# A change to a kernel

A Trainium2 kernel in raw Bass. Each change is traced through the code before it is run; then its result is given, and at the end why.

## The inputs

From the reference program:

~~~python
kernel_name = 'mk_recurrent_d1_jaxref_r8_d6ab42'
_drawn_inputs = setup_inputs
def setup_inputs(seed: int=0):
    np.random.seed(seed)
    _w = jnp.asarray
    def _L0_attn_setup():
        import jax, jax.numpy as jnp
        import numpy as np
        B, L, D, DIN, S, R, K = (2, 128, 128, 256, 16, 64, 4)
        key = jax.random.key(seed)
        ks = jax.random.split(key, 8)
        f = lambda k, sh, sc: jax.random.normal(k, sh, jnp.float32) * sc
        return {'x': f(ks[0], (B, L, D), 1.0), 'norm_w': jnp.ones((D,), jnp.float32), 'W_in': f(ks[1], (D, 2 * DIN), D ** (-0.5)), 'conv_w': f(ks[2], (DIN, 1, K), 0.5), 'conv_b': jnp.zeros((DIN,), jnp.float32), 'W_x': f(ks[3], (DIN, R + 2 * S), DIN ** (-0.5)), 'W_dt': f(ks[4], (R, DIN), R ** (-0.5)), 'b_dt': f(ks[5], (DIN,), 0.1), 'A_log': jnp.log(jnp.broadcast_to(jnp.arange(1, S + 1, dtype=jnp.float32), (DIN, S))), 'D_skip': jnp.ones((DIN,), jnp.float32), 'W_out': f(ks[6], (DIN, D), DIN ** (-0.5))}
    _L0_attn_in = _L0_attn_setup()
    def _L0_ffn_setup():
        import jax, jax.numpy as jnp
        import numpy as np
        E = 8
        D = 128
        H = 256
        TOP_K = 2
        key = jax.random.key(seed)
        k_x, k_g, k_w1, k_w2 = jax.random.split(key, 4)
        B, S = (4, 256)
        inp = {'input': jax.random.normal(k_x, (B, S, D), dtype=jnp.float32), 'Wg': jax.random.normal(k_g, (D, E), dtype=jnp.float32) * 0.02, 'W1': jax.random.normal(k_w1, (E, D, H), dtype=jnp.float32) * 0.02, 'b1': jnp.zeros((E, H), dtype=jnp.float32), 'W2': jax.random.normal(k_w2, (E, H, D), dtype=jnp.float32) * 0.02, 'b2': jnp.zeros((E, D), dtype=jnp.float32)}
        return inp
    _L0_ffn_in = _L0_ffn_setup()
    _d = {'L0_attn_x': _L0_attn_in['x'], 'L0_attn_norm_w': _L0_attn_in['norm_w'], 'L0_attn_W_in': _L0_attn_in['W_in'], 'L0_attn_conv_w': _L0_attn_in['conv_w'], 'L0_attn_conv_b': _L0_attn_in['conv_b'], 'L0_attn_W_x': _L0_attn_in['W_x'], 'L0_attn_W_dt': _L0_attn_in['W_dt'], 'L0_attn_b_dt': _L0_attn_in['b_dt'], 'L0_attn_A_log': _L0_attn_in['A_log'], 'L0_attn_D_skip': _L0_attn_in['D_skip'], 'L0_attn_W_out': _L0_attn_in['W_out'], 'L0_ffn_Wg': _L0_ffn_in['Wg'], 'L0_ffn_W1': _L0_ffn_in['W1'], 'L0_ffn_b1': _L0_ffn_in['b1'], 'L0_ffn_W2': _L0_ffn_in['W2'], 'L0_ffn_b2': _L0_ffn_in['b2']}
    _x0 = _d['L0_attn_x']
    _d['L0_attn_x'] = jax.random.normal(jax.random.fold_in(jax.random.key(seed), 1), (8, 256, 128), dtype=_x0.dtype)
    del _x0
    return _d
def setup_inputs(seed=0):
    import zlib
    import numpy as np
    out = dict(_drawn_inputs(seed))
    spreads = {'L0_attn_norm_w': (1.0, 0.6),
     'L0_attn_conv_b': (0.0, 0.8),
     'L0_attn_D_skip': (1.0, 0.6),
     'L0_ffn_b1': (0.0, 0.77),
     'L0_ffn_b2': (0.0, 0.1)}
    factors = {'L0_attn_W_dt': 4.717, 'L0_attn_b_dt': 8.0, 'L0_attn_A_log': 8.0}
    for name, (base, spread) in spreads.items():
        noise = np.random.default_rng([zlib.crc32(name.encode()), seed]).standard_normal(out[name].shape)
        drawn = base * np.exp(spread * noise) if base else spread * noise
        out[name] = jnp.asarray(drawn.astype(out[name].dtype))
    for name, factor in factors.items():
        out[name] = (out[name] * factor).astype(out[name].dtype)
    return out
~~~

## The kernel

This version passes the check below. Parts that the changes do not touch are left out, as marked.

~~~python
from contextlib import ExitStack
import concourse.bass as bass
from concourse import mybir
ALU = mybir.AluOpType
ACT = mybir.ActivationFunctionType
AX = mybir.AxisListType
F32 = mybir.dt.float32
BF16 = mybir.dt.bfloat16
U32 = mybir.dt.uint32
P = 128
BATCH, SEQ, D = 8, 256, 128
DIN, STATES, RANK, TAPS = 256, 16, 64, 4
EXPERTS, HID = 8, 256
EPS = 1e-5
TOK = BATCH * SEQ
CH = 512
BPC = CH // SEQ
TPC = CH // P
CHUNKS = TOK // CH
# ... lines 20 to 35 stand in the diff
    13: ["m2b", "m2a", "dt", "tn"], 15: ["v0", "v1"], 17: ["gl", "m3b"], 18: ["y2"], 19: ["y3"],
    20: ["m4a"], 22: ["m5a"], 23: ["m5b", "m4b"], 24: ["y4"], 26: ["m6a", "y5", "m7a"], 28: ["m6b", "m7b"],
    29: ["gs"], 31: ["gb"], 32: ["y6"], 35: ["y7"], 36: ["o"],
}
MIDDLE = {
    5: ["tr", "m0b"], 6: ["xc0<"], 7: ["z0", "xc0"], 10: ["xc1"], 11: ["z1"], 13: ["dt"], 15: ["v0", "v1"],
# ... lines 42 to 46 left out
LAST = {
    7: ["m0b", "m1a"], 8: ["m0a"], 11: ["m1b"], 15: ["y0", "m2a"], 16: ["y1"], 18: ["m2b"],
    20: ["m3b", "y2"], 22: ["m4b"], 23: ["m3a", "m4a"], 24: ["y3"], 26: ["m5b"], 27: ["y4"], 28: ["m5a"],
    30: ["y5", "m7b", "m6a"], 31: ["m7a"], 32: ["m6b"], 33: ["y6"], 34: ["y7"], 35: ["o"],
# ... lines 51 to 68 stand in the diff
AUX = 3
OWN = {"o"} | {f"y{e}" for e in range(EXPERTS)} | {f"m{e}{b}" for e in range(EXPERTS) for b in "ab"}
# ... lines 71 to 92 stand in the diff
    with ExitStack() as ctx:
        def sb(name, shape, dt=F32):
            return ctx.enter_context(nc.sbuf_tensor(name, shape, dt))
        def sem(name):
            return ctx.enter_context(nc.semaphore(name))
        x_sb = sb("x_sb", [P, CHUNKS, TPC, D])
        xn = sb("xn", [P, CHUNKS, TPC, D])
        acc = sb("acc", [P, 3, CH])
        s_sb = xn[:, :, :, :].rearrange("p c t d -> p c (t d)")
        xnT = sb("xnT", [P, 2, CH])
        xrT = sb("xrT", [P, BPC, PAD + SEQ])
        zr = sb("zr", [P, DB, CH])
# ... lines 105 to 126 stand in the diff
        w1 = sb("w1", [P, EXPERTS, HID])
        w2 = sb("w2", [P, EXPERTS, HB, D])
# ... lines 129 to 140 stand in the diff
        mv = sb("mv", [P, TILES, 2])
        ve = sb("ve", [P, TILES])
# ... lines 143 to 157 left out
        goh = sb("goh", [P, 2, TPC, EXPERTS])
# ... lines 159 to 177 stand in the diff
        setup = sem("setup")
        vec_t, vec_c, expA, negated = sem("vec_t"), sem("vec_c"), sem("expA"), sem("negated")
        ln_mv, ln_ve, ln_rstd, ln_xn = sem("ln_mv"), sem("ln_ve"), sem("ln_rstd"), sem("ln_xn")
        ln_st = sem("ln_st")
        rms_me, rms_r, rms_xr = sem("rms_me"), sem("rms_r"), sem("rms_xr")
        silu_done, sz_done = sem("silu_done"), sem("sz_done")
        abs_done = sem("abs_done")
# ... lines 185 to 206 stand in the diff
        order_a = [job for job in JOBS if not by_dve(*job)]
        order_v = [job for job in JOBS if by_dve(*job)]
        def bank_of(job, k):
            return px[JOBS.index((job, k)) % AUX]
        def wait_filled(eng, job, k):
            eng.wait_ge(filled, JOBS.index((job, k)) + 1)
        def wait_emptied(eng, job, k):
            if by_dve(job, k):
                eng.wait_ge(dve_emptied, order_v.index((job, k)) + 1)
            else:
                eng.wait_ge(act_emptied, order_a.index((job, k)) + 1)
        def wait_silu(eng, kind, k, b):
            if kind == "z":
                eng.wait_ge(sz_done, DB * k + b + 1)
            elif k == 0:
                eng.wait_ge(silu_first, 1) if b == 0 else wait_emptied(eng, "xc1", 0)
            else:
                eng.wait_ge(silu_done, DB * (k - 1) + b + 1)
# ... lines 225 to 227 left out
        def wait_added(eng, k, e):
            if e < 0:
                wait_emptied(eng, "gb", k)
            elif by_dve(f"y{e}", k):
                wait_emptied(eng, f"y{e}", k)
            else:
                eng.wait_ge(acc_added, pool_experts.index((k, e)) + 1)
        block = ctx.enter_context(nc.Block())
        @block.sync
        def _(sp):
# ... lines 238 to 244 stand in the diff
            sp.dma_start(wdt[0:RANK, :], W_dt[:, :]).then_inc(w_proj, 16)
            sp.dma_start(wg[:, :], Wg[:, :]).then_inc(w_proj, 16)
            sp.dma_start(x_sb[:, 1:CHUNKS], xv_dram[:, TPC:TILES, :].rearrange("p (c t) d -> p c t d", t=TPC))\
                .then_inc(x_rest, 16)
            sp.dma_start(w1[:, :, :], W1.rearrange("e d h -> d e h")).then_inc(w_moe, 16)
            sp.dma_start(w2[:, :, :, :], W2.rearrange("e (b p) d -> p e b d", p=P)).then_inc(w_moe, 16)
            sp.dma_start(wout[:, :, :], W_out.rearrange("(b p) n -> p b n", p=P)).then_inc(w_moe, 16)
# ... lines 252 to 319 stand in the diff
                t = slice(NORM[g].start, NORM[g].stop)
                pool.wait_ge(ln_mv, g + 1)
                pool.tensor_scalar(me[:, t], mv[:, t, 1], 1.0 + EPS, EPS * EPS, ALU.mult, ALU.add).then_inc(rms_me, 1)
                pool.tensor_scalar(ve[:, t], mv[:, t, 1], 1.0, EPS, ALU.mult, ALU.add).then_inc(ln_ve, 1)
# ... lines 324 to 327 left out
            def finish(c):
# ... lines 329 to 334 left out
            def add_expert(k, e):
                wait_added(pool, k, e - 1)
                wait_emptied(pool, f"y{e}", k)
                pool.tensor_tensor(acc[:, k % 3, :], acc[:, k % 3, :], ysc[:, :], ALU.add).then_inc(acc_added, 1)
            inverse_roots(0)
            inverse_roots(1)
            for n in range(END_SLOT + 2):
# ... lines 342 to 372 stand in the diff
                act.activation(acc[:, k % 3, :], acc[:, k % 3, :], ACT.Silu).then_inc(g_done, 1)
            def silu(k):
                act.preload_act_table_set("silu_and_others")
                if k == 1:
                    wait_all_emptied(act, ("z0", "z1"), 0)
# ... lines 378 to 384 stand in the diff
                    silu_of_experts(k - 2)
                act.preload_act_table_set("natural_log_exp_and_others")
            def log1p_exp(k, b):
                act.wait_ge(abs_done, DB * k + b + 1)
                act.activation(ev[:, b, :], ev[:, b, :], ACT.Exp, scale=-1.0).then_inc(e_done, 1)
# ... lines 390 to 392 left out
            def empty(job, k):
# ... lines 394 to 405 left out
                elif job in ("z0", "z1"):
                    b = int(job[1])
                    if k == 0:
                        ins = act.activation(sz[:, k, b], src[:, :], ACT.Copy)
                    else:
                        act.wait_ge(dt_done, DB * (k - 1) + b + 1)
                        ins = act.activation(zr[:, b, :], src[:, :], ACT.Copy)
                elif job in ("xc0", "xc1"):
                    b = int(job[2])
                    if k == 0:
                        ins = act.activation(xc[:, k, b], src[:, :], ACT.Silu, bias=cols[:, V_CB + b:V_CB + b + 1])
                    else:
# ... lines 418 to 430 stand in the diff
                        act.wait_ge(corr_done, DB * (k - 1) + b + 1)
                        act.wait_ge(dt_done, DB * (k - 1) + b + 1)
                    act.activation(ev[:, b, :], src[:, :], ACT.Abs, bias=cols[:, V_BDT + b:V_BDT + b + 1])\
# ... lines 434 to 436 left out
                    ins = act.activation(rl[:, b, :], src[:, :], ACT.Relu, bias=cols[:, V_BDT + b:V_BDT + b + 1])
                elif job == "gs":
                    ins = act.activation(sT[:, :], src[0:TPC * EXPERTS, 0:P], ACT.Copy)
# ... lines 440 to 460 left out
            def gate_e(k):
                wait_emptied(act, "gl", k)
                act.activation(gex[:, :, :], glc[:, :, :], ACT.Exp).then_inc(gate_exp, 1)
            for job in PRE_JOBS:
                empty(job, 0)
                if job == "xc0":
                    wait_emptied(act, "xc0", 0)
# ... lines 468 to 481 stand in the diff
                    gate_e(k)
                for k, _ in steps_at(n, "silu"):
                    silu(k)
                for job, k in SLOTS.get(n, []):
                    empty(job, k)
                for k, b in steps_at(n, "log1p"):
                    log1p_exp(k, b)
            silu_of_experts(CHUNKS - 1)
            assert order == order_a
# ... lines 491 to 499 stand in the diff
                    last = dve.bn_stats(st[:, i, :], x_sb[:, i // TPC, i % TPC, :])
                last.then_inc(ln_st, 1)
                dve.wait_ge(ln_st, g + 1)
                for i in NORM[g]:
                    last = dve.bn_aggr(mv[:, i, :], st[:, i, :])
                last.then_inc(ln_mv, 1)
            def normalise(k):
# ... lines 507 to 532 left out
            dve.wait_ge(vec_c, 1)
            dve.tensor_scalar(x0, src, cw[:, TAPS - 1:TAPS], cols[:, V_CB:V_CB + 1], ALU.mult, ALU.add)\
                .then_inc(conv_step, 1)
            for t in range(1, TAPS):
                dve.wait_ge(conv_step, t)
                ins = dve.scalar_tensor_tensor(x0[:, :, t:], src[:, :, 0:SEQ - t], cw[:, TAPS - 1 - t:TAPS - t],
# ... lines 539 to 559 stand in the diff
                    n[0] += 1
                    ins.then_inc(gate_step, 1)
                    dve.wait_ge(gate_step, n[0])
                src = bank_of("gl", k)[:, 0:TPC * EXPERTS].rearrange("p (t e) -> p t e", e=EXPERTS)
                wide = [P, TPC, EXPERTS]
                order.append(("gl", k))
# ... lines 566 to 597 left out
            def correction(k, b, i):
                if i == 0:
                    dve.wait_ge(e_done, DB * k + b + 1)
                    dve.tensor_scalar(corr[:, b, :], ev[:, b, :], 1.0, -1.0, ALU.add, ALU.add).then_inc(round_done, 1)
                    return
                dve.wait_ge(round_done, DB * k + b + 1)
                dve.tensor_tensor(corr[:, b, :], corr[:, b, :], ev[:, b, :], ALU.subtract).then_inc(corr_done, 1)
# ... lines 605 to 647 stand in the diff
                    return
                order.append((job, k))
                wait_filled(dve, job, k)
                if job == "o":
                    dve.tensor_tensor(s_sb[:, k, :], src[:, :], xn[:, k].rearrange("p t d -> p (t d)"),
                                      ALU.add).then_inc(dve_emptied, 1)
# ... lines 654 to 656 left out
                for i in range(TPC):
                    t = slice(i * D, (i + 1) * D)
                    last = dve.scalar_tensor_tensor(acc[:, k % 3, t], src[:, t], score[:, k % 2, i, e:e + 1],
                                                    acc[:, k % 3, t], ALU.mult, ALU.add)
# ... lines 661 to 687 stand in the diff
                    normalise(k)
# ... lines 689 to 700 stand in the diff
            k = CHUNKS - 1
            wait_emptied(dve, "o", k)
            dve.wait_ge(g_done, k + 1)
            dve.tensor_tensor(s_sb[:, k, :], s_sb[:, k, :], acc[:, k % 3, :], ALU.mult).then_inc(last_sg_done, 1)
            dve.wait_ge(last_sg_done, 1)
            dve.tensor_tensor(s_sb[:, k, :], s_sb[:, k, :], x_sb[:, k].rearrange("p t d -> p (t d)"),
                              ALU.add).then_inc(last_done, 1)
# ... lines 708 to 741 stand in the diff
                second = not started and (job, k) in STARTED
                j = JOBS.index((job, k))
                dst = px[j % AUX]
                if j >= AUX:
                    wait_emptied(pe, *JOBS[j - AUX])
                if job == "tn":
# ... lines 748 to 754 left out
                elif job in ("z0", "z1"):
# ... lines 756 to 759 left out
                    last = pe.matmul(dst[:, :], win[:, o:o + P], xrT[:, :, PAD:PAD + SEQ], start=True, stop=True)
                elif (job, k) == ("xc0", 0):
                    wait_emptied(pe, "tr", k)
                    pe.wait_ge(w_tap, 16 * N_TAP)
                    last = pe.matmul(dst[:, :], win[:, 0:P], xrT[:, :, PAD:PAD + SEQ], start=True, stop=True)
# ... lines 765 to 789 stand in the diff
                        pe.wait_ge(w_proj, 16 * N_PROJ)
                    for i in range(TPC):
                        last = pe.matmul(dst[:, i * EXPERTS:(i + 1) * EXPERTS], xnT[:, k % 2, i * P:(i + 1) * P], wg[:, :],
                                         start=True, stop=True)
                elif job == "gs":
                    pe.wait_ge(gate_step, GATE_STEPS * (k + 1))
                    last = pe.transpose(dst[0:TPC * EXPERTS, 0:P], score[:, k % 2].rearrange("p t e -> p (t e)"),
# ... lines 797 to 802 left out
                elif job[0] == "m":
# ... lines 804 to 807 left out
                    last = pe.matmul(dst[:, :], w1[:, e, b * P:(b + 1) * P], xnT[:, k % 2, :], start=True, stop=True)
                elif job[0] == "y":
                    e = int(job[1])
                    wait_all_emptied(pe, (f"m{e}a", f"m{e}b"), k)
                    for i in range(TPC // 2) if started else range(TPC // 2, TPC) if second else range(TPC):
                        for b in range(HB):
# ... lines 814 to 821 stand in the diff
                if not started:
                    last.then_inc(filled, 1)
            for job in PRE_JOBS:
# ... lines 825 to 839 stand in the diff
        "L0_attn_W_dt", "L0_attn_b_dt", "L0_attn_A_log", "L0_attn_D_skip", "L0_attn_W_out",
# ... lines 841 to 855 left out
~~~

## The check

Each version is built for the chip and then run in the instruction-level simulator with its race detector on. The run must end, and the outputs must be finite and agree with the reference within bounds. A version can fail by a data race, a semaphore race, a deadlock, NaN or inf, wrong values, a read of memory that it has not written, or a refusal by the build. The simulator fills memory that was never written with NaN and refuses most reads of bytes that still belong to an earlier tile.

## Change 1, to the kernel above

~~~diff
--- before.py
+++ after.py
@@ -20,16 +20,17 @@
 TILES = TOK // P
 NORM = [range(0, TPC), range(TPC, TILES)]
 DB = DIN // P
-GD = P // STATES
-GL = 32 // GD
-NQ = P // 32
-UNITS = DB * GL * NQ
-PACK = NQ
+WIDE = DB * CH
+UNITS = CHUNKS * STATES
+HALF = 2 * STATES
+PIECE = 4
+PIECES = STATES // PIECE
+C_RING, DEC_RING, HS_RING, HC_RING = 3, 3, 3, 3
 HB = HID // P
 PAD = TAPS - 1
 FAR = 1.0e28
-V_A, V_B1, V_BDT, V_CB, V_DS, V_NW, V_END = 0, 32, 48, 50, 52, 54, 55
-PRE_JOBS = ["tr", "xc0", "xc1", "dt", "v0", "tn", "B", "C", "v1", "m0a"]
+V_B1, V_BDT, V_CB, V_DS, V_NW, V_END = 0, 16, 18, 20, 22, 23
+PRE_JOBS = ["tr", "xc0", "xc1", "dt", "v0", "v1", "tn", "m0a"]
 EARLY = {0: ["m1a", "gl", "z0"], 2: ["m0b", "z1"], 3: ["m1b"], 5: ["gs"], 6: ["gb"]}
 FIRST = {
     4: ["y0"], 5: ["tr"], 6: ["z1", "y1", "xc0<"], 8: ["xc0"], 9: ["m3a"], 10: ["xc1<"], 12: ["z0", "xc1"],
@@ -51,18 +52,14 @@
 }
 STEPS = [{
     "silu": [13], "log1p": [15, 15], "correct": [16, 16, 16, 16], "sum_dt": [15, 15], "times_dt": [18, 21],
-    "split_1": [19, 19, 25, 25], "split_2": [22, 22, 26, 26], "scale_rows": [4], "normalise": [14],
-    "gate": [19, 20, 20, 20, 21, 21], "gate_e": [19], "sum_y": [18, 34], "gate_z": [18, 34],
+    "scale_rows": [4], "normalise": [14], "gate": [19, 20, 20, 20, 21, 21], "gate_e": [19], "gate_y": [35],
 }, {
     "silu": [12], "log1p": [15, 15], "correct": [16, 16, 17, 19], "sum_dt": [16, 20], "times_dt": [18, 21],
-    "split_1": [21, 21, 23, 24], "split_2": [22, 24, 25, 27], "scale_rows": [4], "normalise": [11],
-    "gate": [19, 20, 20, 20, 20, 20], "gate_e": [20], "sum_y": [18, 33], "finish": [20], "gate_z": [20, 34],
+    "scale_rows": [4], "normalise": [11], "gate": [19, 20, 20, 20, 20, 20], "gate_e": [20], "finish": [20],
+    "gate_y": [35],
 }]
-START = {
-    "gate": [1, 1, 1, 3, 3, 3], "gate_e": [0], "correct": [0, 0], "sum_dt": [0], "times_dt": [6],
-    "split_1": [6, 6], "split_2": [12, 13],
-}
-END = {"sum_y": [20, 31], "gate_z": [28, 35]}
+START = {"gate": [1, 1, 1, 3, 3, 3], "gate_e": [0]}
+END = {"gate_y": [35]}
 LEAD = 2
 LAG = 2
 DVE_EXPERTS = [20, 30, 31]
@@ -71,22 +68,19 @@
 SLOTS = {n: [(j, 0) for j in EARLY[n]] for n in EARLY}
 for c in range(CHUNKS):
     for n, jobs in (FIRST if c == 0 else MIDDLE if c < CHUNKS - 1 else LAST).items():
-        SLOTS.setdefault(UNITS * c + n, []).extend((j, c if j in OWN else c + 1) for j in jobs)
+        SLOTS.setdefault(HALF * c + n, []).extend((j, c if j in OWN else c + 1) for j in jobs)
 SLOTS = {n: SLOTS[n] for n in sorted(SLOTS)}
 JOBS = [(j, 0) for j in PRE_JOBS] + [(j, k) for n in SLOTS for j, k in SLOTS[n] if j[-1] != "<"]
 STARTED = {(j[:-1], k) for n in SLOTS for j, k in SLOTS[n] if j[-1] == "<"}
 def by_dve(job, k):
     return job in ("gl", "o") or (job, k) == ("xc0", 0) or job[0] == "y" and EXPERTS * k + int(job[1]) in DVE_EXPERTS
-def place(u):
-    n = u % UNITS
-    return n // (GL * NQ), n // NQ % GL, n % NQ
-END_SLOT = max(max(SLOTS), CHUNKS * UNITS + LAG)
+END_SLOT = max(max(SLOTS), CHUNKS * HALF + 2 * LAG)
 GATE_STEPS = 13
 def steps_at(n, name):
     found = [(0, i) for i, m in enumerate(START.get(name, [])) if m == n]
     for c in range(CHUNKS):
         table = END if c == CHUNKS - 1 else STEPS[min(c, 1)]
-        found += [(c + 1, i) for i, m in enumerate(table.get(name, [])) if UNITS * c + m == n]
+        found += [(c + 1, i) for i, m in enumerate(table.get(name, [])) if HALF * c + m == n]
     return found
 def mamba_moe(nc, x, norm_w, W_in, conv_w, conv_b, W_x, W_dt, b_dt, A_log, D_skip, W_out,
               Wg, W1, b1, W2, b2, out):
@@ -105,22 +99,19 @@
         xv = sb("xv", [P, DB, CH])
         sz = sb("sz", [P, 2, DB, CH])
         xc = sb("xc", [P, 2, DB, CH])
-        Bt = sb("Bt", [P, 2, CH])
-        Ct = sb("Ct", [P, 2, CH])
-        dtp = sb("dtp", [P, CH])
+        Ct = sb("Ct", [P, C_RING, PIECE, CH])
+        dtp = sb("dtp", [P, 2, CH])
         ev = sb("ev", [P, DB, CH])
         rl = sb("rl", [P, DB, CH])
         xr = rl[:, 0, :].rearrange("p (t d) -> p t d", d=D)
         lg1p, corr = zr, xv
-        parts = sb("parts", [P, DB, 2, 3, CH])
-        stack = sb("stack", [P, DB, NQ, 2, CH])
+        dt = sb("dt", [P, 2, DB, CH])
+        u = sb("u", [P, 2, DB, CH])
         win = sb("win", [P, 2 * DIN])
         wtap = sb("wtap", [P, TAPS, DIN])
-        cwb = parts[:, 0, 0, 0:2, :].rearrange("p a b -> p (a b)").rearrange("p (d k) -> p d k", k=TAPS)
+        cwb = u[:, 1, :, :].rearrange("p a b -> p (a b)").rearrange("p (d k) -> p d k", k=TAPS)
         cw = sb("cw", [P, TAPS])
         wx = sb("wx", [P, DB, RANK + 2 * STATES])
-        wB = sb("wB", [P, DB, GD, STATES])
-        wC = sb("wC", [P, DB, GD, STATES])
         wdt = sb("wdt", [P, DIN])
         wout = sb("wout", [P, DB, D])
         wg = sb("wg", [P, EXPERTS])
@@ -129,12 +120,11 @@
         b2d = sb("b2d", [TPC * EXPERTS, TPC, D])
         rows = sb("rows", [V_END, P])
         cols = sb("cols", [P, V_END])
-        negA = sb("negA", [P, 32])
+        alog = sb("alog", [P, DB, STATES])
+        negA = sb("negA", [P, DB, STATES])
         ident = sb("ident", [P, P])
-        own = sb("own", [P, GD])
-        sel = sb("sel", [96, GL, GD, STATES], BF16)
-        sel_first = sb("sel_first", [P, NQ, GD, STATES], BF16)
-        rsel = sb("rsel", [P, GL, 32])
+        sel = sb("sel", [P, STATES, P])
+        skip = sb("skip", [P, DB, P])
         iota8 = sb("iota8", [P, TPC, EXPERTS])
         mhalf = sb("mhalf", [P, TILES])
         st = sb("st", [P, TILES, 6])
@@ -159,19 +149,19 @@
         gw = sb("gw", [P, 2, TPC, EXPERTS])
         score = sb("score", [P, 2, TPC, EXPERTS])
         sT = sb("sT", [TPC * EXPERTS, P])
-        dec = sb("dec", [P, 3, CH])
-        dbu = sb("dbu", [P, 2, CH])
-        hs = sb("hs", [P, 3, CH])
-        hc = sb("hc", [P, 2 * PACK, CH])
+        dec = sb("dec", [P, DEC_RING, DB, CH])
+        hs = sb("hs", [P, HS_RING, DB, CH])
+        hc = sb("hc", [P, HC_RING, DB, CH])
         hT = sb("hT", [P, 2, HB, CH])
         ysc = sb("ysc", [P, CH])
         yg = sb("yg", [P, DB, CH])
-        def bank(name):
-            return ctx.enter_context(nc.psum_tensor(name, [P, CH], F32))
-        pd = [bank(f"pd{i}") for i in range(2)]
-        pu = [bank(f"pu{i}") for i in range(2)]
-        py = bank("py")
-        px = [bank(f"px{i}") for i in range(AUX)]
+        c_rows = nc.dram_tensor("c_rows", [CHUNKS, STATES, CH], F32, kind="Internal").ap()
+        def banks(name, n):
+            return ctx.enter_context(nc.psum_tensor(name, [P, n, CH], F32))
+        pB = banks("pB", 1)
+        pdbu = banks("pdbu", DB)
+        py = banks("py", DB)
+        px = [banks(f"px{i}", 1)[:, 0, :] for i in range(AUX)]
         x_first, x_rest = sem("x_first"), sem("x_rest")
         w_rows, w_tap, w_proj, w_moe = sem("w_rows"), sem("w_tap"), sem("w_proj"), sem("w_moe")
         consts = sem("consts")
@@ -185,22 +175,21 @@
         conv_step, silu_first = sem("conv_step"), sem("silu_first")
         last_sg_done, last_done = sem("last_sg_done"), sem("last_done")
         acc_added = sem("acc_added")
-        BC_there = sem("BC_there")
+        c_out, c_in = sem("c_out"), [sem(f"c_in{i}") for i in range(C_RING)]
         e_done, l_done = sem("e_done"), sem("l_done")
         round_done, corr_done = sem("round_done"), sem("corr_done")
         lsum_done, dt_done = sem("lsum_done"), sem("dt_done")
-        u_done, far_done, r1_done, r2_done = sem("u_done"), sem("far_done"), sem("r1_done"), sem("r2_done")
-        stacked = [sem("stacked0"), sem("stacked1")]
+        u_done, far_done = sem("u_done"), sem("far_done")
         gate_exp, gate_step = sem("gate_exp"), sem("gate_step")
         filled = sem("filled")
         act_emptied, dve_emptied = sem("act_emptied"), sem("dve_emptied")
-        dt_spread, u_spread = sem("dt_spread"), sem("u_spread")
+        B_spread = sem("B_spread")
         decay_done, dbu_done, scan_done, hc_done = sem("decay_done"), sem("dbu_done"), sem("scan_done"), sem("hc_done")
+        hc_last = sem("hc_last")
         reduced = sem("reduced")
-        y_taken, yg_done = sem("y_taken"), sem("yg_done")
+        yg_done = sem("yg_done")
         g_done, sg_done, o_done, stored = sem("g_done"), sem("sg_done"), sem("o_done"), sem("stored")
-        NBC = 2 * GD
-        N_SETUP = 4 + TAPS + 2 * DB + NQ + 3 + GL
+        N_CONV, N_SETUP = 3 + TAPS, 3 + TAPS + 1 + DB
         N_ROWS, N_TAP, N_PROJ, N_MOE = 6, 3, 3, 3 + TPC
         xv_dram = x.rearrange("b (h p) d -> p (b h) d", p=P)
         ov_dram = out.rearrange("b (h p) d -> p (b h) d", p=P)
@@ -238,7 +227,7 @@
             sp.dma_start(x_sb[:, 0], xv_dram[:, 0:TPC, :]).then_inc(x_first, 16)
             sp.dma_start(rows[V_NW:V_NW + 1, :], norm_w.rearrange("(b p) -> b p", p=P)).then_inc(w_rows, 16)
             sp.dma_start(rows[V_CB:V_CB + 2, :], conv_b.rearrange("(b p) -> b p", p=P)).then_inc(w_rows, 16)
-            sp.dma_start(rows[V_A:V_A + 32, :], A_log.rearrange("(g d) s -> g (d s)", d=GD)).then_inc(w_rows, 16)
+            sp.dma_start(alog[:, :, :], A_log.rearrange("(b p) s -> p b s", p=P)).then_inc(w_rows, 16)
             sp.dma_start(rows[V_B1:V_B1 + 16, :], b1.rearrange("e (b p) -> (e b) p", p=P)).then_inc(w_rows, 16)
             sp.dma_start(win[:, :], W_in[:, :]).then_inc(w_tap, 16)
             sp.dma_start(wx[:, :, :], W_x.rearrange("(b p) n -> p b n", p=P)).then_inc(w_proj, 16)
@@ -252,68 +241,49 @@
             sp.wait_ge(consts, 2)
             for i in range(TPC):
                 sp.dma_start(b2d[i * EXPERTS:(i + 1) * EXPERTS, i, :], b2[:, :]).then_inc(w_moe, 16)
-            def restack(k):
-                for b in range(DB):
-                    if k > 0:
-                        sp.wait_ge(dt_spread, UNITS * (k - 1) + (b + 1) * UNITS // DB)
-                        sp.wait_ge(u_spread, UNITS * (k - 1) + (b + 1) * UNITS // DB)
-                    for p in range(3):
-                        if p == 0:
-                            sp.wait_ge(far_done, DB * k + b + 1)
-                        else:
-                            sp.wait_ge((r1_done, r2_done)[p - 1], 2 * (DB * k + b + 1))
-                        for q in range(NQ):
-                            sp.dma_start(stack[32 * p:32 * p + 32, b, q, :, :],
-                                         parts[32 * q:32 * q + 32, b, :, p, :]).then_inc(stacked[b], 16)
-            def repeat_BC(k):
+            def spread_C(k, j):
+                g = PIECES * k + j
+                if g >= C_RING:
+                    sp.wait_ge(hc_done, DB * PIECE * (g - C_RING + 1))
+                sp.dma_start(Ct[:, g % C_RING], c_rows[k, PIECE * j:PIECE * (j + 1), :].partition_broadcast(P))\
+                    .then_inc(c_in[g % C_RING], 16)
+            for k in range(CHUNKS):
                 wait_emptied(sp, "dt", k)
-                if k > 1:
-                    sp.wait_ge(dbu_done, UNITS * (k - 1))
-                    sp.wait_ge(hc_done, UNITS * (k - 1))
-                for t, o in ((Bt, RANK), (Ct, RANK + STATES)):
-                    for d in range(GD):
-                        sp.dma_start(t[STATES * d:STATES * (d + 1), k % 2, :], dtp[o:o + STATES, :])\
-                            .then_inc(BC_there, 16)
-            for k in range(CHUNKS):
-                if k > 0:
-                    repeat_BC(k)
-                restack(k)
+                sp.dma_start(c_rows[k], dtp[RANK + STATES:RANK + 2 * STATES, k % 2, :]).then_inc(c_out, 16)
+                sp.wait_ge(c_out, 16 * (k + 1))
+                for j in range(PIECES):
+                    spread_C(k, j)
             for k in range(CHUNKS):
                 sp.wait_ge(*((o_done, k + 1) if k < CHUNKS - 1 else (last_done, 1)))
                 sp.dma_start(ov_dram[:, k * TPC:(k + 1) * TPC, :], xn[:, k]).then_inc(stored, 16)
             sp.wait_ge(stored, 16 * CHUNKS)
-        def times_C(eng, u):
-            c = u // UNITS
-            eng.wait_ge(scan_done, u + 1)
-            if u >= 2 * PACK:
-                eng.wait_ge(reduced, u // PACK - 1)
-            if u % UNITS == 0:
-                wait_emptied(eng, "C", 0) if c == 0 else eng.wait_ge(BC_there, 16 * NBC * c)
-            eng.tensor_tensor(hc[:, u % (2 * PACK), :], hs[:, u % 3, :], Ct[:, c % 2, :], ALU.mult)\
-                .then_inc(hc_done, 1)
+        def times_C(eng, n):
+            k, s = n // STATES, n % STATES
+            g = PIECES * k + s // PIECE
+            eng.wait_ge(scan_done, n + 1)
+            eng.wait_ge(c_in[g % C_RING], 16 * (g // C_RING + 1))
+            if n >= HC_RING:
+                eng.wait_ge(reduced, n - HC_RING + 1)
+            for b in range(DB):
+                eng.tensor_tensor(hc[:, n % HC_RING, b, :], hs[:, n % HS_RING, b, :], Ct[:, g % C_RING, s % PIECE, :],
+                                  ALU.mult).then_inc(hc_last if n == UNITS - 1 else hc_done, 1)
         def softplus_sum(eng, k, b):
             eng.wait_ge(l_done, DB * k + b + 1)
             eng.wait_ge(corr_done, DB * k + b + 1)
             eng.tensor_tensor(lg1p[:, b, :], lg1p[:, b, :], corr[:, b, :], ALU.subtract).then_inc(lsum_done, 1)
             eng.wait_ge(lsum_done, DB * k + b + 1)
-            if k > 0:
-                eng.wait_ge(stacked[b], 16 * 3 * NQ * k)
+            if k >= 2:
+                eng.wait_ge(decay_done, DB * STATES * (k - 1))
             wait_emptied(eng, f"v{b}", k)
-            eng.tensor_tensor(parts[:, b, 0, 0, :], lg1p[:, b, :], rl[:, b, :], ALU.add).then_inc(dt_done, 1)
+            eng.tensor_tensor(dt[:, k % 2, b, :], lg1p[:, b, :], rl[:, b, :], ALU.add).then_inc(dt_done, 1)
         @block.gpsimd
         def _(pool):
             pool.memset(ident[:, :], 0.0).then_inc(consts, 1)
             pool.memset(b2d[:, :, :], 0.0).then_inc(consts, 1)
             pool.memset(mhalf[:, :], -0.5).then_inc(consts, 1)
-            pool.memset(own[:, :], 1.0).then_inc(consts, 1)
-            pool.wait_ge(consts, 4)
+            pool.wait_ge(consts, 3)
             pool.affine_select(out=ident[:, :], in_=ident[:, :], compare_op=ALU.not_equal, fill=1.0,
                                base=0, pattern=[[-1, P]], channel_multiplier=1).then_inc(consts, 1)
-            pool.affine_select(out=own[:, :], in_=own[:, :], compare_op=ALU.is_ge, fill=0.0,
-                               base=0, pattern=[[-STATES, GD]], channel_multiplier=1).then_inc(consts, 1)
-            pool.wait_ge(consts, 6)
-            pool.affine_select(out=own[:, :], in_=own[:, :], compare_op=ALU.is_ge, fill=0.0,
-                               base=STATES - 1, pattern=[[STATES, GD]], channel_multiplier=-1).then_inc(consts, 1)
             for e in range(EXPERTS):
                 pool.memset(iota8[:, :, e:e + 1], float(e)).then_inc(consts, 1)
             def inverse_roots(g):
@@ -342,31 +312,31 @@
                 for job, k in SLOTS.get(n - 1, []):
                     if job[0] == "y" and job[-1] != "<" and not by_dve(job, k):
                         add_expert(k, int(job[1]))
-                if n < CHUNKS * UNITS - 1:
-                    times_C(pool, n)
+                if n % 2 == 1 and n // 2 < UNITS - 1:
+                    times_C(pool, n // 2)
                 for k, b in steps_at(n, "sum_dt"):
-                    softplus_sum(pool, k, b + (k == 0))
+                    softplus_sum(pool, k, b)
                 for k, _ in steps_at(n, "finish"):
                     finish(k - 2)
             finish(CHUNKS - 2)
         @block.scalar
         def _(act):
-            act.dma_start(parts[:, 0, 0, 0:2, :].rearrange("p a b -> p (a b)"),
+            act.dma_start(u[:, 1, :, :].rearrange("p a b -> p (a b)"),
                           conv_w.rearrange("d a k -> a (d k)").to_broadcast([P, DIN * TAPS])).then_inc(w_tap, 16)
             act.dma_start(cw[:, :], conv_w.rearrange("(b p) a k -> p b (a k)", p=P)[:, 0]).then_inc(w_tap, 16)
             act.dma_start(rows[V_BDT:V_BDT + 2, :], b_dt.rearrange("(b p) -> b p", p=P)).then_inc(w_rows, 16)
             act.dma_start(rows[V_DS:V_DS + 2, :], D_skip.rearrange("(b p) -> b p", p=P)).then_inc(w_rows, 16)
             act.preload_act_table_set("silu_and_others")
             act.wait_ge(vec_t, 1)
-            act.activation(cols[:, :], pd[0][:, 0:V_END], ACT.Copy).then_inc(vec_c, 1)
+            act.activation(cols[:, :], pB[:, 0, 0:V_END], ACT.Copy).then_inc(vec_c, 1)
             act.wait_ge(vec_c, 1)
-            def decay(u):
-                b, gl, q = place(u)
-                g = (b * NQ + q) * GL + gl
-                act.wait_ge(dt_spread, u + 1)
-                if u >= 3:
-                    act.wait_ge(scan_done, u - 2)
-                act.activation(dec[:, u % 3, :], pd[u % 2][:, :], ACT.Exp, scale=negA[:, g:g + 1])\
+            def decay(n, b):
+                k, s = n // STATES, n % STATES
+                if s == 0 and b == 0:
+                    act.wait_ge(far_done, k + 1)
+                if n >= DEC_RING:
+                    act.wait_ge(scan_done, n - DEC_RING + 1)
+                act.activation(dec[:, n % DEC_RING, b, :], dt[:, k % 2, b, :], ACT.Exp, scale=negA[:, b, s:s + 1])\
                     .then_inc(decay_done, 1)
             def silu_of_experts(k):
                 wait_added(act, k, EXPERTS - 1)
@@ -378,7 +348,7 @@
                     act.activation(sz[:, 0], sz[:, 0], ACT.Silu).then_inc(sz_done, 2)
                 wait_all_emptied(act, ("z0", "z1", "xc0", "xc1"), k)
                 if k >= 2:
-                    act.wait_ge(yg_done, DB * (k - 1))
+                    act.wait_ge(yg_done, k - 1)
                 act.activation(xc[:, k % 2], xv[:, :, :], ACT.Silu).then_inc(silu_done, 2)
                 act.activation(sz[:, k % 2], zr[:, :, :], ACT.Silu).then_inc(sz_done, 2)
                 if k >= 2:
@@ -418,13 +388,10 @@
                         act.wait_ge(lsum_done, DB * (k - 1) + b + 1)
                         ins = act.activation(xv[:, b, :], src[:, :], ACT.Identity, bias=cols[:, V_CB + b:V_CB + b + 1])
                 elif job == "dt":
-                    if k > 1:
-                        act.wait_ge(BC_there, 16 * NBC * (k - 1))
-                    ins = act.activation(dtp[0:RANK + 2 * STATES, :], src[0:RANK + 2 * STATES, :], ACT.Copy)
-                elif job == "B":
-                    ins = act.activation(Bt[:, k % 2, :], src[:, :], ACT.Copy)
-                elif job == "C":
-                    ins = act.activation(Ct[:, k % 2, :], src[:, :], ACT.Copy)
+                    if k >= 2:
+                        act.wait_ge(c_out, 16 * (k - 1))
+                        act.wait_ge(B_spread, STATES * (k - 1))
+                    ins = act.activation(dtp[0:RANK + 2 * STATES, k % 2, :], src[0:RANK + 2 * STATES, :], ACT.Copy)
                 elif job in ("v0", "v1"):
                     b = int(job[1])
                     if k > 0:
@@ -468,14 +435,15 @@
                     act.activation(xc[:, 0, 0], xv[:, 0], ACT.Silu).then_inc(silu_first, 1)
                 if job == "xc1":
                     act.preload_act_table_set("natural_log_exp_and_others")
-                    act.activation(negA[:, :], cols[:, V_A:V_A + 32], ACT.Exp).then_inc(expA, 1)
+                    act.activation(negA[:, :, :], alog[:, :, :], ACT.Exp).then_inc(expA, 1)
             act.wait_ge(negated, 1)
             for n in range(LEAD):
-                decay(n)
+                for b in range(DB):
+                    decay(n, b)
             for n in range(END_SLOT + 1):
-                if n + LEAD < CHUNKS * UNITS:
-                    decay(n + LEAD)
-                elif n + LEAD == CHUNKS * UNITS:
+                if n // 2 + LEAD < UNITS:
+                    decay(n // 2 + LEAD, n % 2)
+                elif n == 2 * (UNITS - LEAD):
                     act.preload_act_table_set("silu_and_others")
                     silu_of_experts(CHUNKS - 2)
                 for k, _ in steps_at(n, "gate_e"):
@@ -491,9 +459,8 @@
         @block.vector
         def _(dve):
             dve.memset(xrT[:, :, 0:PAD], 0.0).then_inc(setup, 1)
-            dve.memset(dtp[RANK + 2 * STATES:P, :], 0.0).then_inc(setup, 1)
+            dve.memset(dtp[RANK + 2 * STATES:P, :, :], 0.0).then_inc(setup, 1)
             dve.memset(wdt[RANK:P, :], 0.0).then_inc(setup, 1)
-            dve.memset(rsel[:, :, :], 0.0).then_inc(setup, 1)
             def stats(g):
                 dve.wait_ge((x_first, x_rest)[g], 16)
                 for i in NORM[g]:
@@ -539,21 +506,11 @@
                                                x0[:, :, t:], ALU.mult, ALU.add)
                 ins.then_inc(*((conv_step, 1) if t < TAPS - 1 else (dve_emptied, 1)))
             normalise(0)
-            dve.wait_ge(w_proj, 16 * N_PROJ)
+            dve.wait_ge(consts, 4)
+            dve.tensor_copy(sel[:, :, :], ident[:, RANK:RANK + STATES, None].to_broadcast([P, STATES, P])).then_inc(setup, 1)
             for b in range(DB):
-                for w, o in ((wB, RANK), (wC, RANK + STATES)):
-                    dve.tensor_copy(w[:, b], wx[:, b, None, o:o + STATES].to_broadcast([P, GD, STATES]))\
-                        .then_inc(setup, 1)
-            dve.wait_ge(consts, 7)
-            for q in range(NQ):
-                dve.tensor_copy(sel_first[:, q], ident[:, 32 * q:32 * q + GD, None].to_broadcast([P, GD, STATES]))\
+                dve.tensor_scalar(skip[:, b, :], ident[:, :], cols[:, V_DS + b:V_DS + b + 1], None, ALU.mult)\
                     .then_inc(setup, 1)
-            for p in range(3):
-                s = slice(32 * p, 32 * p + 32)
-                dve.tensor_copy(sel[s, :, :, :].rearrange("p g d s -> p (g d) s"),
-                                ident[s, s, None].to_broadcast([32, 32, STATES])).then_inc(setup, 1)
-            for g in range(GL):
-                dve.tensor_copy(rsel[:, g, g * GD:(g + 1) * GD], own[:, :]).then_inc(setup, 1)
             def gate(k):
                 n = [GATE_STEPS * k]
                 def link(ins):
@@ -605,43 +562,34 @@
             def times_dt(k, b):
                 dve.wait_ge(dt_done, DB * k + b + 1)
                 wait_silu(dve, "xc", k, b)
-                dve.tensor_tensor(parts[:, b, 1, 0, :], parts[:, b, 0, 0, :], xc[:, k % 2, b], ALU.mult).then_inc(u_done, 1)
-                dve.wait_ge(u_done, DB * k + b + 1)
-                dve.memset(parts[:, b, 0, 0, SEQ:CH:SEQ], FAR).then_inc(far_done, 1)
-                dve.wait_ge(far_done, DB * k + b + 1)
-            def split(k, b, kind, p):
-                if p == 0:
-                    dve.wait_ge(far_done, DB * k + b + 1)
-                else:
-                    dve.wait_ge(r1_done, 2 * (DB * k + b) + kind + 1)
-                src = parts[:, b, kind, p, :]
-                up = src.bitcast(BF16).rearrange("p (t two) -> p t two", two=2)[:, :, 1]
-                dve.tensor_tensor(parts[:, b, kind, p + 1, :], src, up, ALU.subtract).then_inc((r1_done, r2_done)[p], 1)
-            def times_B(u):
-                c = u // UNITS
-                dve.wait_ge(u_spread, u + 1)
-                if u >= 2:
-                    dve.wait_ge(scan_done, u - 1)
-                if u % UNITS == 0:
-                    wait_emptied(dve, "B", 0) if c == 0 else dve.wait_ge(BC_there, 16 * NBC * c)
-                dve.tensor_tensor(dbu[:, u % 2, :], pu[u % 2][:, :], Bt[:, c % 2, :], ALU.mult).then_inc(dbu_done, 1)
-            def scan(u):
-                dve.wait_ge(decay_done, u + 1)
-                dve.wait_ge(dbu_done, u + 1)
-                if u >= 3:
-                    dve.wait_ge(hc_done, u - 2)
-                dve.tensor_tensor_scan(hs[:, u % 3, :], dec[:, u % 3, :], dbu[:, u % 2, :], 0.0, ALU.mult, ALU.add)\
+                dve.tensor_tensor(u[:, k % 2, b, :], dt[:, k % 2, b, :], xc[:, k % 2, b], ALU.mult).then_inc(u_done, 1)
+                if b == DB - 1:
+                    dve.wait_ge(u_done, DB * (k + 1))
+                    dve.memset(dt[:, k % 2].rearrange("p b t -> p (b t)")[:, 0:WIDE:SEQ], FAR).then_inc(far_done, 1)
+            def times_B(n):
+                k = n // STATES
+                dve.wait_ge(B_spread, n + 1)
+                if n % STATES == 0:
+                    dve.wait_ge(u_done, DB * (k + 1))
+                if n > 0:
+                    dve.wait_ge(scan_done, n)
+                dve.tensor_tensor(pdbu[:, :, :], u[:, k % 2], pB[:, :, :].to_broadcast([P, DB, CH]), ALU.mult)\
+                    .then_inc(dbu_done, 1)
+            def scan(n):
+                dve.wait_ge(decay_done, DB * (n + 1))
+                dve.wait_ge(dbu_done, n + 1)
+                if n >= HS_RING:
+                    dve.wait_ge(hc_done, DB * (n - HS_RING + 1))
+                dve.tensor_tensor_scan(hs[:, n % HS_RING].rearrange("p b t -> p (b t)"),
+                                       dec[:, n % DEC_RING].rearrange("p b t -> p (b t)"),
+                                       pdbu[:, :, :].rearrange("p b t -> p (b t)"), 0.0, ALU.mult, ALU.add)\
                     .then_inc(scan_done, 1)
-            def sum_y(c, b):
-                dve.wait_ge(reduced, UNITS // PACK * c + (b + 1) * UNITS // PACK // DB)
-                if c > 0:
-                    wait_filled(dve, "o", c - 1)
-                dve.scalar_tensor_tensor(yg[:, b, :], xc[:, c % 2, b, :], cols[:, V_DS + b:V_DS + b + 1], py[:, :],
-                                         ALU.mult, ALU.add).then_inc(y_taken, 1)
-            def gate_z(c, b):
-                dve.wait_ge(y_taken, DB * c + b + 1)
-                wait_silu(dve, "z", c, b)
-                dve.tensor_tensor(yg[:, b, :], yg[:, b, :], sz[:, c % 2, b, :], ALU.mult).then_inc(yg_done, 1)
+            def gate_y(k):
+                dve.wait_ge(reduced, STATES * (k + 1))
+                if k > 0:
+                    wait_filled(dve, "o", k - 1)
+                wait_silu(dve, "z", k, DB - 1)
+                dve.tensor_tensor(yg[:, :, :], py[:, :, :], sz[:, k % 2], ALU.mult).then_inc(yg_done, 1)
             def empty(job, k):
                 src = bank_of(job, k)
                 if not by_dve(job, k) or job == "gl":
@@ -661,27 +609,20 @@
                 last.then_inc(dve_emptied, 1)
             stats(1)
             dve.wait_ge(expA, 1)
-            dve.tensor_scalar(negA[:, :], negA[:, :], -1.0, None, ALU.mult).then_inc(negated, 1)
-            correction(0, 0, 0)
-            correction(0, 0, 1)
-            softplus_sum(dve, 0, 0)
-            times_dt(0, 0)
-            for kind in range(2):
-                split(0, 0, kind, 0)
-                split(0, 0, kind, 1)
-            times_B(0)
+            dve.tensor_scalar(negA[:, :, :], negA[:, :, :], -1.0, None, ALU.mult).then_inc(negated, 1)
+            for b in range(DB):
+                correction(0, b, 0)
+                correction(0, b, 1)
+                softplus_sum(dve, 0, b)
+                times_dt(0, b)
             gates = [gate(k) for k in range(CHUNKS)]
             for n in range(END_SLOT + 2):
-                if n + 1 < CHUNKS * UNITS:
-                    times_B(n + 1)
-                if n < CHUNKS * UNITS:
-                    scan(n)
-                if n == CHUNKS * UNITS - 1:
-                    times_C(dve, n)
-                for k, b in steps_at(n, "sum_y"):
-                    sum_y(k - 1, b)
-                for k, b in steps_at(n, "gate_z"):
-                    gate_z(k - 1, b)
+                if n < 2 * UNITS:
+                    scan(n // 2) if n % 2 else times_B(n // 2)
+                if n == 2 * UNITS - 1:
+                    times_C(dve, UNITS - 1)
+                for k, _ in steps_at(n, "gate_y"):
+                    gate_y(k - 1)
                 for k, _ in steps_at(n, "scale_rows"):
                     scale_rows(k)
                 for k, _ in steps_at(n, "normalise"):
@@ -689,12 +630,9 @@
                 for k, _ in steps_at(n, "gate"):
                     next(gates[k])
                 for k, i in steps_at(n, "correct"):
-                    correction(k, i // 2 + (k == 0), i % 2)
+                    correction(k, i // 2, i % 2)
                 for k, b in steps_at(n, "times_dt"):
-                    times_dt(k, b + (k == 0))
-                for p, name in enumerate(("split_1", "split_2")):
-                    for k, i in steps_at(n, name):
-                        split(k, i // 2 + (k == 0), i % 2, p)
+                    times_dt(k, b)
                 for job, k in SLOTS.get(n - 1, []):
                     empty(job, k) if job[-1] != "<" else None
             assert order == order_v
@@ -708,34 +646,30 @@
         @block.tensor
         def _(pe):
             pe.wait_ge(w_rows, 16 * N_ROWS)
-            pe.wait_ge(consts, 7)
-            pe.transpose(pd[0][:, 0:V_END], rows[:, :], ident[0:V_END, 0:V_END]).then_inc(vec_t, 1)
-            def spread(u, kind):
-                b, gl, q = place(u)
-                if u == PACK or u % (GL * NQ) == 0 and u > 0:
-                    pe.wait_ge(stacked[b], 16 * 3 * NQ * (u // UNITS + 1))
-                w = sel[:, gl].rearrange("p d s -> p (d s)")
-                dst, used, done = ((pd, decay_done, dt_spread), (pu, dbu_done, u_spread))[kind]
-                if u >= 2:
-                    pe.wait_ge(used, u - 1)
-                if u < PACK:
-                    pe.wait_ge(r2_done, kind + 1)
-                    for part in range(3):
-                        up = parts[:, b, kind, part, :].bitcast(BF16).rearrange("p (t two) -> p t two", two=2)[:, :, 1]
-                        last = pe.matmul(dst[u % 2][:, :], sel_first[:, q].rearrange("p d s -> p (d s)"), up,
-                                         start=part == 0, stop=part == 2)
-                    last.then_inc(done, 1)
-                    return
-                up = stack[0:96, b, q, kind, :].bitcast(BF16).rearrange("p (t two) -> p t two", two=2)[:, :, 1]
-                pe.matmul(dst[u % 2][:, :], w, up, start=True, stop=True).then_inc(done, 1)
-            def reduce_pack(m):
-                block_, gl = m // GL, m % GL
-                pe.wait_ge(hc_done, PACK * (m + 1))
-                if gl == 0 and block_ > 0:
-                    pe.wait_ge(y_taken, block_)
-                for q in range(NQ):
-                    last = pe.matmul(py[32 * q:32 * q + 32, :], rsel[:, gl, :], hc[:, (PACK * m + q) % (2 * PACK), :],
-                                     start=gl == 0, stop=gl == GL - 1)
+            pe.wait_ge(consts, 4)
+            pe.transpose(pB[:, 0, 0:V_END], rows[:, :], ident[0:V_END, 0:V_END]).then_inc(vec_t, 1)
+            def spread_B(n):
+                k, s = n // STATES, n % STATES
+                if s == 0:
+                    wait_emptied(pe, "dt", k)
+                if n > 0:
+                    pe.wait_ge(dbu_done, n)
+                pe.matmul(pB[:, 0, :], sel[:, s, :], dtp[:, k % 2, :], start=True, stop=True).then_inc(B_spread, 1)
+            def skip_xc(k):
+                for b in range(DB):
+                    wait_silu(pe, "xc", k, b)
+                if k > 0:
+                    pe.wait_ge(yg_done, k)
+                for b in range(DB):
+                    pe.matmul(py[:, b, :], skip[:, b, :], xc[:, k % 2, b, :], start=True, stop=False)
+            def reduce(n):
+                k, s = n // STATES, n % STATES
+                if s == 0:
+                    skip_xc(k)
+                for b in range(DB):
+                    pe.wait_ge(hc_last, b + 1) if n == UNITS - 1 else pe.wait_ge(hc_done, DB * n + b + 1)
+                    last = pe.matmul(py[:, b, :], ident[:, :], hc[:, n % HC_RING, b, :], start=False,
+                                     stop=s == STATES - 1)
                 last.then_inc(reduced, 1)
             def fill(job, k):
                 started, job = job[-1] == "<", job.rstrip("<")
@@ -765,25 +699,23 @@
                 elif job in ("xc0", "xc1"):
                     wait_emptied(pe, "tr", k)
                     if k == 0:
-                        pe.wait_ge(setup, 4 + TAPS)
+                        pe.wait_ge(setup, N_CONV)
                     b = int(job[2])
                     for t in (range(2) if started else range(2, TAPS) if second else range(TAPS)):
                         last = pe.matmul(dst[:, :], wtap[:, t, b * P:(b + 1) * P], xrT[:, :, t:t + SEQ],
                                          start=t == 0, stop=t == TAPS - 1)
-                elif job in ("dt", "B", "C"):
-                    if k == 0:
-                        pe.wait_ge(setup, 4 + TAPS + 2 * DB)
+                elif job == "dt":
+                    if k == 0:
+                        pe.wait_ge(w_proj, 16 * N_PROJ)
                     for b in range(DB):
-                        w = {"dt": wx[:, b, :], "B": wB[:, b].rearrange("p d s -> p (d s)"),
-                             "C": wC[:, b].rearrange("p d s -> p (d s)")}[job]
                         wait_silu(pe, "xc", k, b)
-                        last = pe.matmul(dst[0:RANK + 2 * STATES if job == "dt" else P, :], w, xc[:, k % 2, b, :],
+                        last = pe.matmul(dst[0:RANK + 2 * STATES, :], wx[:, b, :], xc[:, k % 2, b, :],
                                          start=b == 0, stop=b == DB - 1)
                 elif job in ("v0", "v1"):
                     wait_emptied(pe, "dt", k)
                     b = int(job[1])
-                    pe.wait_ge(setup, 4)
-                    last = pe.matmul(dst[:, :], wdt[:, b * P:(b + 1) * P], dtp[:, :], start=True, stop=True)
+                    pe.wait_ge(setup, 3)
+                    last = pe.matmul(dst[:, :], wdt[:, b * P:(b + 1) * P], dtp[:, k % 2, :], start=True, stop=True)
                 elif job == "gl":
                     wait_emptied(pe, "tn", k)
                     if k == 0:
@@ -814,8 +746,8 @@
                             last = pe.matmul(dst[:, i * D:(i + 1) * D], hT[:, e % 2, b, i * P:(i + 1) * P], w2[:, e, b, :],
                                              start=b == 0, stop=b == HB - 1)
                 else:
+                    pe.wait_ge(yg_done, k + 1)
                     for b in range(DB):
-                        pe.wait_ge(yg_done, DB * k + b + 1)
                         for i in range(TPC):
                             last = pe.matmul(dst[:, i * D:(i + 1) * D], yg[:, b, i * P:(i + 1) * P], wout[:, b, :],
                                              start=b + i == 0, stop=(b, i) == (DB - 1, TPC - 1))
@@ -825,15 +757,12 @@
                 fill(job, 0)
             pe.wait_ge(setup, N_SETUP)
             pe.wait_ge(vec_c, 1)
-            for n in range(LEAD):
-                spread(n, 0)
-                spread(n, 1)
+            spread_B(0)
             for n in range(END_SLOT + 1):
-                if n + LEAD < CHUNKS * UNITS:
-                    spread(n + LEAD, 0)
-                    spread(n + LEAD, 1)
-                if n >= LAG and (n - LAG) % PACK == PACK - 1 and n - LAG < CHUNKS * UNITS:
-                    reduce_pack((n - LAG) // PACK)
+                if n % 2 == 1 and n // 2 + 1 < UNITS:
+                    spread_B(n // 2 + 1)
+                if n % 2 == 0 and 0 <= n // 2 - LAG < UNITS:
+                    reduce(n // 2 - LAG)
                 for job, k in SLOTS.get(n, []):
                     fill(job, k)
 _INS = ["L0_attn_x", "L0_attn_norm_w", "L0_attn_W_in", "L0_attn_conv_w", "L0_attn_conv_b", "L0_attn_W_x",
~~~

### Trace

1. The diff in order.
   - Constants: `HALF`=32, `UNITS`=64, rings of 3. `V_END`=23; B and C leave `PRE_JOBS`, and `v1` moves before `tn`.
   - Step tables: split steps go; `gate_y` at 35.
   - Buffers: `Ct` [P,3,4,512], `dtp` doubled, `dt`/`u` doubled, `dec`/`hs`/`hc` [P,3,2,512], `alog`, fp32 `sel`, `skip`, DRAM `c_rows`. PSUM becomes `pB`, `pdbu`, `py`, `px`.
   - Semaphores: `c_out`, `c_in[3]`, `B_spread`, `hc_last`.
   - SP: C goes through DRAM with broadcasts. Pool: fewer `consts`, new `times_C`. ACT: `decay(n, b)`, `dt` waits. DVE: `times_B`, `scan`, `gate_y`. PE: `spread_B`, `skip_xc`, `reduce`.

2. Space. PSUM: 1+2+2+3 = 8 banks, exactly full. In SBUF the removed `parts` (24576 B), `stack` (32768), old `hc` (16384), `dec`, `hs`, `dbu`, `Bt`, `Ct` and others come to about 105 KB. The new arrays come to about 91 KB. Use shrinks.

3. Startup counts. `rows` gets 4 SP and 2 ACT transfers on `w_rows` with `alog` included: 6 = `N_ROWS`. Rows 0-15, 16-17, 18-19, 20-21 and 22 fill all 23 transposed rows. ACT reads `alog` after `vec_t`, which PE raises only after `w_rows` ≥ 96, so the load is ordered. `consts`: three memsets, a wait for 3, then the select makes 4. PE and DVE wait for 4; the later iota memsets come behind it on the same Pool queue. Any unseen wait on `consts` is not printed. `setup`: 3 memsets, 4 tap copies (as `N_CONV` and the passing `4 + TAPS` imply), 1 `sel`, 2 `skip` = 10 = `N_SETUP`.

4. Does dropping DVE's `w_proj` wait expose a read? `wx`, `wdt`, `wg` are now read only by PE. `dt` at k=0 has `pe.wait_ge(w_proj, 16 * N_PROJ)` and precedes v0. `cwb` now aliases `u[:, 1]`, first overwritten by `times_dt(1, 0)` on DVE at slot 18, long after `N_CONV` released PE's tap matmuls.

5. The B path. `sel[:, s, :]` is one only in partition 64+s, so the matmul copies `dtp[64+s]` to all 128 outputs. Rows 96-127 of both `dtp` halves are zeroed and `v0` waits for setup 3, so no NaN enters. `spread_B(0)` follows `vec_c`, closing the reuse of `pB`. `spread_B(n)` waits `dbu_done` ≥ n, i.e. `times_B(n-1)` has read the bank. `spread_B(16)` at slot 31 waits for `dt` of chunk 1, emptied near slot 13.

6. Operands of `times_B`: `u` in SBUF, `pB` in PSUM, fp32 output in `pdbu`. The Trainium skill's PSUM page allows a VectorE instruction one PSUM tensor input and 4-byte writes; `scan` has `dec` in SBUF and `pdbu` in PSUM, and `gate_y` has only `py` there. `times_B(n)` waits `scan_done` ≥ n before rewriting `pdbu`; `scan(n)` waits `dbu_done` ≥ n+1. Pool's `times_C` touches SBUF only.

7. Is the state reset at each batch and at the half boundary of the wide scan? The memset covers `0:1024:256` = 0, 256, 512, 768. It runs after both `u` products (`u_done` ≥ 2(k+1)). The largest product is 1e28 × 16^8 ≈ 4.3e37, below fp32's limit, and the exponential is 0. Decay of chunk k starts with `far_done` ≥ k+1. Chunk 1's first decay, `decay(16, 0)`, is at ACT slot 28, after `times_dt(1, 1)` at 21.

8. Decay ring. n=3 waits `scan_done` ≥ 1, the reader of slot 0; n=63 waits 61, the scan of unit 60. `scan(n)` waits `decay_done` ≥ 2(n+1), both halves. For `hs`, `scan(3)` waits `hc_done` ≥ 2 and `scan(63)` waits 122, which Pool units 0-60 provide. These are the exact earlier readers.

9. C path. SP writes `c_rows[k]`, waits 16(k+1), then broadcasts. g=3 waits `hc_done` ≥ 8, units 0-3; g=15 waits 104, units 0-51, the users of piece 12. For g=3 the consumer waits `c_in[0]` ≥ 32; for g=15, 96. A second DMA on one `c_in` starts only after the previous one was consumed, so partial increments cannot mix. Could SP block before chunk 2's rows leave? It first needs g=7, `hc_done` ≥ 40, i.e. unit 19 at Pool slot 39; no cycle.

10. `dtp` reuse. `dt` for k=2 at slot 45 waits `c_out` ≥ 16 and `B_spread` ≥ 16. The first closes the DMA read of half 0. The second closes the spreads and the older v matmuls, since PE completes matmuls in program order according to the Trainium skill's TensorE page.

11. `dt` reuse. Pool's `softplus_sum(2, b)` waits `decay_done` ≥ 32, all chunk-0 decays; DVE's reads and the memset precede those through `far_done`. `u` is written and read on DVE; `times_B` at a chunk start waits `u_done` ≥ 2(k+1).

12. Product ring and final unit. Pool's n=3 waits `reduced` ≥ 1; `reduce` increments only after both halves. Unit 62 is Pool slot 125. Unit 63 is DVE's at slot 127, waits `reduced` ≥ 61 (PE slot 124), and signals `hc_last`, so two engines never increment `hc_done`. `reduce(63)` at PE slot 130 waits `hc_last` 1 and 2.

13. `py`. `skip_xc` opens both banks with `start=True`, each a separate bank; sixteen identity matmuls add with `start=False`. `skip_xc(1)` at slot 36 waits `yg_done` ≥ 1; `gate_y(0)` sits at DVE slot 35 behind `reduced` ≥ 16, given at PE slot 34. The last `gate_y(3)` is at 131, and `o` at 132. No bank collision and no cycle. `silu(2)` overwrites `xc`/`sz` half 0 after `yg_done` ≥ 1, which implies the skip matmuls finished. `yg` is protected by `wait_filled` of the previous `o`.

14. Cross-engine stall at slots 15-18. Pool at 15 does unit 7, then waits for DVE's correction at slot 16; DVE there needs `B_spread` 9 (PE slot 15) and `scan_done` 8, its own. `scan(8)` at 17 needs `hc_done` 12, already given. `times_dt(1, 0)` at 18 needs Pool's slot 15. At start, ACT slot 0 `gate_e(0)` waits for DVE slot 1, whose `scan(0)` needs the decays made before the loop. Removing B and C shifts the job ring, but `v0` still waits xc0, `v1` waits xc1, `tn` waits dt, all emptied in that order.

15. Every printed reuse has an exact count, and the arithmetic gives the same recurrence plus D-skip. The riskiest access is Pool's read of the broadcast `Ct` slot, closed by `eng.wait_ge(c_in[g % C_RING], 16 * (g // C_RING + 1))`. Residual risk lies in unseen counts on `consts` or `setup`. The forecast is a pass.

Verdict before the run: it passes the check (chance of passing: 85 in 100).

### Result

The version passed the check. It also gave the right result on a Trainium2 chip.

## Why change 1 passed

A near version failed with a data race:

~~~text
RaceCondition: Single-core race (core 0)
WRITE(pdbu) without proper synchronization with prior op READ(pdbu) which is DVE instruction #98, but this WRITE is only synchronized with DVE instructions through #93.
Prior Instruction I-1618 : DVE TensorScalarPtr wait:S[dbu_done]>=3 out=[dt.float32@hs_set+2048:[[3072, 128], [1, 1024]]] in=[dt.float32@dec_set+2048:[[3072, 128], [1, 1024]], 0, dt.float32@pdbu_set:[[1024, 128], [1, 1024]]] op0=AluOpType.mult reverse0=False op1=AluOpType.add reverse1=False apply_transpose=False is_tensor_scalar_addr=False is_scalar_tensor_tensor=True is_tensor_tensor_scan=True negate_second_output=False  update:S[scan_done]++1
[cut]
~~~

From that version to this one:

~~~diff
--- before.py
+++ after.py
@@ -186,4 +186,5 @@
         B_spread = sem("B_spread")
         decay_done, dbu_done, scan_done, hc_done = sem("decay_done"), sem("dbu_done"), sem("scan_done"), sem("hc_done")
+        hc_last = sem("hc_last")
         reduced = sem("reduced")
         yg_done = sem("yg_done")
@@ -266,5 +267,5 @@
             for b in range(DB):
                 eng.tensor_tensor(hc[:, n % HC_RING, b, :], hs[:, n % HS_RING, b, :], Ct[:, g % C_RING, s % PIECE, :],
-                                  ALU.mult).then_inc(hc_done, 1)
+                                  ALU.mult).then_inc(hc_last if n == UNITS - 1 else hc_done, 1)
         def softplus_sum(eng, k, b):
             eng.wait_ge(l_done, DB * k + b + 1)
@@ -571,4 +572,6 @@
                 if n % STATES == 0:
                     dve.wait_ge(u_done, DB * (k + 1))
+                if n > 0:
+                    dve.wait_ge(scan_done, n)
                 dve.tensor_tensor(pdbu[:, :, :], u[:, k % 2], pB[:, :, :].to_broadcast([P, DB, CH]), ALU.mult)\
                     .then_inc(dbu_done, 1)
@@ -665,5 +668,5 @@
                     skip_xc(k)
                 for b in range(DB):
-                    pe.wait_ge(hc_done, DB * n + b + 1)
+                    pe.wait_ge(hc_last, b + 1) if n == UNITS - 1 else pe.wait_ge(hc_done, DB * n + b + 1)
                     last = pe.matmul(py[:, b, :], ident[:, :], hc[:, n % HC_RING, b, :], start=False,
                                      stop=s == STATES - 1)
~~~

The change makes `pdbu` a single buffer that two DVE instructions share. `times_B(n)` overwrites it and `scan(n)` reads it, so `times_B(n + 1)` must not write before the scan has finished. This is where the design could most easily have broken. The line that keeps it right is `dve.wait_ge(scan_done, n)` under `if n > 0`.

The near version lacks that wait. It also lacks the `hc_last` split, but those lines touch neither `pdbu` nor its ordering. Its message gives the prior op as a scan with `wait:S[dbu_done]>=3`, reading `pdbu_set` with `hs_set+2048` and `dec_set+2048`. That is unit 2, whose ring slot 2 starts at 2 × 1024. The printed part of the message does not show the unsynchronised write, but only `times_B` writes `pdbu`, and the next one after `scan(2)` is `times_B(3)`. The DVE was ordered only through #93, while the read is #98. With the line present, `times_B(3)` waits for `scan_done` ≥ 3, which only `scan(2)` completes.

The deciding rule comes from the message: the checker does not accept program order on DVE between a read and a later write of the same PSUM bytes. The skill pages measure only same-engine read-after-write as unsafe without a wait, so whether this reversed pair harms a chip is not settled. The near version on a chip: not run.

The other direction is held by `dve.wait_ge(dbu_done, n + 1)` in `scan`.

The trace in hindsight. The forecast was right. Step 6 decided it: it quotes the wait for `scan_done` ≥ n before `pdbu` is rewritten, the line whose absence failed the near version. Step 15 ranks the `Ct` read as riskiest, while the only run failure at hand is on `pdbu`.

Step 13's "`o` at 132" is false for the PE fill: `LAST` puts `o` at 35, so it is 96 + 35 = 131. Only the DVE emptying is at 132.

Step 11 is incomplete: "`u` is written and read on DVE" and `u_done` do not order the overwrite of `u` after its last read. `scan(15)` waiting `dbu_done` ≥ 16 does.

Step 3's tap copies and `consts` waits rest partly on left-out lines; the pass settles those doubts.

To carry over. When a change makes one buffer serve consecutive iterations on DVE, check for a semaphore wait in both directions, including from the last read to the next write on the same engine, because the race detector does not take program order for it.
